# A change to a kernel

A Trainium2 kernel in Tile. Each change is traced through the code before it is run; then its result is given, and at the end why.

## The inputs

From the reference program:

~~~python
kernel_name = 'mk_macaron_d1_jaxref_r8_1e36f4'
~~~

The reference program's inputs, by name, type and shape:

~~~text
L0_attn_x: float32 [8, 512, 128]
L0_attn_Q: float32 [16, 64, 128]
L0_attn_K: float32 [16, 64, 128]
L0_attn_VO: float32 [16, 128, 128]
L0_ffn_qweights: int32 [6, 128, 128]
L0_ffn_scales: float32 [6, 128, 8]
L0_ffn_biases: float32 [6, 128]
L0_ffn_lora_a: float32 [6, 32, 128]
L0_ffn_lora_b: float32 [6, 128, 32]
L0_ffn_ln_gamma: float32 [3, 128]
L0_ffn_ln_beta: float32 [3, 128]
~~~

## The kernel

This version passes the check below.

~~~python
import math
from contextlib import ExitStack
import concourse.bass as bass
import concourse.tile as tile
from concourse import mybir
from concourse.bass import ts
from concourse.masks import make_identity
from concourse._compat import with_exitstack
F32 = mybir.dt.float32
I32 = mybir.dt.int32
AF = mybir.ActivationFunctionType
ALU = mybir.AluOpType
AX = mybir.AxisListType
@with_exitstack
def kernel_body(
    ctx: ExitStack,
    tc: tile.TileContext,
    x: bass.AP,
    wq: bass.AP,
    wk: bass.AP,
    vo: bass.AP,
    qweights: bass.AP,
    scales: bass.AP,
    biases: bass.AP,
    lora_a: bass.AP,
    lora_b: bass.AP,
    ln_gamma: bass.AP,
    ln_beta: bass.AP,
    out: bass.AP,
):
    nc = tc.nc
    B, T, D = x.shape
    H, R, _ = wq.shape
    NL = qweights.shape[0]
    NB = NL // 2
    NG = scales.shape[2]
    GROUP = D // NG
    LR = lora_a.shape[1]
    P = 128
    NC = T // P
    Q4 = P // 32
    EPS = 1e-5
    HP = H // 2
    SUP = 32.0
    assert 2 * R == P and H % 2 == 0
    assert D == P and T == NC * P == 512
    const = ctx.enter_context(tc.tile_pool(name="const", bufs=1))
    work = ctx.enter_context(tc.tile_pool(name="work", bufs=3))
    small = ctx.enter_context(tc.tile_pool(name="small", bufs=8))
    class Psum:
        def __init__(self):
            self.names, self.stack = ["start", "attention", "end"], ExitStack()
        def next(self):
            self.stack.close()
            self.tile = self.stack.enter_context(tc.tile_pool(
                name=f"psum_{self.names.pop(0)}", bufs=1, space=bass.MemoryType.PSUM,
                reuse_waits="tile",
            )).tile
    psum = Psum()
    psum.next()
    ctx.callback(psum.stack.close)
    def bank(name, tag):
        if tag == "scores":
            p = psum.tile([P, 2, NC, P], F32, tag=tag, name=name, bufs=2)
            return p[:, 0]
        return psum.tile([P, NC, P], F32, tag=tag, name=name, bufs=1)
    ident = const.tile([P, P], F32, name="ident")
    make_identity(nc, ident)
    mhalf = const.tile([P, NC], F32, name="mhalf")
    nc.gpsimd.memset(mhalf, -0.5)
    sts = const.tile([P, 6, NC, 9], F32, name="sts")
    nc.gpsimd.memset(sts, 0.0)
    nc.gpsimd.memset(sts[:, :, :, 8:9], D * EPS)
    dummy = const.tile([P, 4], F32, name="dummy")
    nc.gpsimd.memset(dummy, 0.0)
    xs = [const.tile([P, NC, D], F32, name=f"x{b}") for b in range(B)]
    def load_x(b, c0=0, c1=NC):
        nc.sync.dma_start(
            out=xs[b][:, c0:c1, :], in_=x[b].rearrange("(p c) d -> p c d", c=NC)[:, c0:c1, :]
        )
    G = 3
    q_i = work.tile([P, 8, D], I32, tag="v", name="q_i", bufs=3)
    qk_sb = work.tile([P, 2, HP, D], F32, tag="eT", name="qk_sb", bufs=3)
    q_sb, k_sb = qk_sb[:, 0, :, :], qk_sb[:, 1, :, :]
    sc = const.tile([P, NL, NG], F32, name="sc")
    la = [const.tile([LR, G, D], F32, name=f"la{i}") for i in range(2)]
    lb = [const.tile([P, G, LR], F32, name=f"lb{i}") for i in range(2)]
    bias_rows = const.tile([NL, D], F32, name="bias_rows")
    gb_rows = const.tile([2 * NB, D], F32, name="gb_rows")
    bias_bc = const.tile([P, NB, D], F32, name="bias_bc")
    vo_sb = const.tile([P, H, D], F32, name="vo_sb")
    def load_q(l0, l1, queue):
        queue.dma_start(
            out=q_i[:, l0:l1, :], in_=qweights.rearrange("l o d -> o l d")[:, l0:l1, :]
        )
    def load_la(i, queue):
        queue.dma_start(out=la[i], in_=lora_a.rearrange("l r d -> r l d")[:, G * i : G * i + G, :])
    def load_lb(i):
        nc.sync.dma_start(
            out=lb[i], in_=lora_b.rearrange("l o r -> o l r")[:, G * i : G * i + G, :]
        )
    def load_projections(g0, g1):
        for dst, src in ((q_sb, wq), (k_sb, wk)):
            nc.sync.dma_start(
                out=dst[:, g0:g1, :],
                in_=src.rearrange("(g two) r d -> (two r) g d", two=2)[:, g0:g1, :],
            )
    load_lb(0)
    load_q(0, 1, nc.scalar)
    load_x(0, 0, 2)
    nc.scalar.dma_start(out=sc, in_=scales.rearrange("l o g -> o l g"))
    load_la(0, nc.scalar)
    nc.sync.dma_start(out=bias_rows, in_=biases)
    load_x(0, 2, NC)
    load_q(1, G, nc.scalar)
    load_lb(1)
    nc.sync.dma_start(out=gb_rows[0:NB, :], in_=ln_gamma)
    nc.sync.dma_start(out=gb_rows[NB : 2 * NB, :], in_=ln_beta)
    load_la(1, nc.sync)
    load_q(G, NL, nc.sync)
    load_projections(0, 1)
    load_x(1)
    load_projections(1, HP)
    load_x(2)
    nc.sync.dma_start(
        out=bias_bc,
        in_=biases.rearrange("(k two) d -> two k d", two=2)[0].partition_broadcast(P),
    )
    nc.sync.dma_start(out=vo_sb, in_=vo.rearrange("h d e -> d h e"))
    for b in range(3, B):
        load_x(b)
    tasks = []
    def at(t, fn, *args):
        tasks.append((t, len(tasks), fn, args))
    def run_tasks():
        for _, _, fn, args in sorted(tasks, key=lambda x: x[:2]):
            fn(*args)
        tasks.clear()
    block = nc.cur_bb.bb.instructions
    begin = len(block)
    def table(fn):
        nc.scalar.activation(dummy[:, 0:1], dummy[:, 1:2], fn)
    warm = {}
    def busy(n):
        for _ in range(n):
            nc.tensor.transpose(warm["p"], ident, ident)
    def idle_bank(tag):
        if tag == "scores":
            p = psum.tile([P, 2, T], F32, tag=tag, name=f"warm_{tag}", bufs=2)
            warm["p"] = p[:, 0, :P]
        else:
            warm["p"] = bank(f"warm_{tag}", tag)[:, 0, :]
    cols = const.tile([P, NL], F32, name="cols")
    gb = const.tile([P, 2 * NB], F32, name="gb")
    def columns(rows, dst):
        n = rows.shape[0]
        pt = bank(f"pt_cols{n}_{dst is gb}", "acc1")
        nc.tensor.transpose(pt[:, 0, :n], rows, ident[:n, :n])
        return lambda: nc.scalar.copy(dst, pt[:, 0, :n])
    sc75 = const.tile([P, NL, NG], F32, name="sc75")
    w = [const.tile([P, G, NG, GROUP], F32, name=f"w{i}") for i in range(2)]
    lbT = [const.tile([LR, G, P], F32, name=f"lbT{i}") for i in range(2)]
    wT = const.tile([P, NL, P], F32, name="wT")
    nat = const.tile([P, 2, P], F32, name="nat")
    def dequantized(l0, l1):
        i, n = l0 // G, l1 - l0
        nc.vector.scalar_tensor_tensor(
            w[i][:, l0 - G * i : l1 - G * i],
            q_i[:, l0:l1, :].rearrange("p l (g k) -> p l g k", k=GROUP), -7.5,
            sc75[:, l0:l1, :].unsqueeze(3).to_broadcast([P, n, NG, GROUP]), ALU.add, ALU.mult,
        )
    def lora_turn(i):
        pt = bank(f"pt_lb{i}", f"acc{i}")
        for l in range(G):
            nc.tensor.transpose(pt[:LR, l, :], lb[i][:, l, :], ident)
        return lambda: nc.scalar.copy(lbT[i], pt[:LR, :G, :])
    def weights(l0, l1, tag):
        i, n = l0 // G, l1 - l0
        pt = bank(f"pt_w{l0}", tag)
        for l in range(n):
            nc.tensor.matmul(
                pt[:, l, :], lhsT=w[i].rearrange("p l g k -> p l (g k)")[:, l0 - G * i + l, :],
                rhs=ident, is_transpose=True, start=l == 0, stop=False,
            )
        for l in range(n):
            nc.tensor.matmul(
                pt[:, l, :], lhsT=la[i][:, l0 - G * i + l, :], rhs=lbT[i][:, l0 - G * i + l, :],
                start=False, stop=l == n - 1,
            )
        return lambda: nc.scalar.copy(wT[:, l0:l1, :], pt[:, :n, :])
    wX = {}
    def natural(m, tag):
        pt = bank(f"pt_nat{m}", tag)
        nc.tensor.transpose(pt[:, 0, :], wT[:, 2 * m + 1, :], ident)
        return lambda: nc.scalar.copy(nat[:, m, :], pt[:, 0, :])
    def multiplied(ks, m, tag):
        pt = bank(f"pt_x{ks[0]}{m}", tag)
        x = const.tile([P, len(ks), P], F32, name=f"wx{ks[0]}{m}")
        for i, k in enumerate(ks):
            nc.tensor.matmul(
                pt[:, i, :], lhsT=nat[:, m, :], rhs=wT[:, 2 * k, :], start=True, stop=True
            )
            wX[k, m] = x[:, i, :]
        return lambda: nc.scalar.copy(x, pt[:, : len(ks), :])
    col = [cols[:, l : l + 1] for l in range(NL)]
    consts = [
        {k: const.tile([P, 1], F32, name=f"const{known}{k}") for k in range(known + 1, NB + 1)}
        for known in range(2)
    ]
    def constants(tag):
        pt = bank("pt_const", tag)
        for i, (k, m) in enumerate(((2, 1), (1, 0), (2, 0))):
            nc.tensor.matmul(
                pt[:, 0, i : i + 1], lhsT=wT[:, 2 * k, :], rhs=col[2 * m + 1],
                start=i == 0, stop=i == 2,
            )
        def keep():
            for i, (known, k, b) in enumerate(((1, 2, col[4]), (0, 1, col[2]), (0, 2, consts[1][2]))):
                nc.scalar.activation(consts[known][k], pt[:, 0, i : i + 1], AF.Identity, bias=b)
            nc.gpsimd.tensor_tensor(consts[1][3], col[3], col[5], ALU.add)
            nc.gpsimd.tensor_tensor(consts[0][3], consts[1][3], col[1], ALU.add)
        return keep
    def lay(t, t_keep, fn, *args):
        kept = []
        at(t, lambda: kept.append(fn(*args)))
        at(t_keep, lambda: kept[0]())
    qT_w = const.tile([P, HP, P], F32, name="qT_w")
    kT_w = const.tile([P, HP, P], F32, name="kT_w")
    def projection_weights(src, dst, g0, g1, scale, tag, t, t_keep):
        kept = []
        def turn():
            kept.append(bank(f"pt_{tag}{g0}", tag))
            for g in range(g0, g1):
                nc.tensor.transpose(kept[0][:, g - g0, :], src[:, g, :], ident)
        at(t, turn)
        at(t_keep, lambda: nc.scalar.mul(dst[:, g0:g1, :], kept[0][:, : g1 - g0, :], scale))
    def far_projection_weights():
        p = psum.tile([P, 2, T], F32, tag="scores", name="pt_far", bufs=2)
        p = p.rearrange("p i (g d) -> p i g d", d=P)
        for i, src in enumerate((q_sb, k_sb)):
            for g in range(NC):
                nc.tensor.transpose(p[:, i, g, :], src[:, NC + g, :], ident)
        def keep():
            nc.scalar.mul(qT_w[:, NC:, :], p[:, 0], 1.0 / math.sqrt(D))
            nc.scalar.copy(kT_w[:, NC:, :], p[:, 1])
        return keep
    def transposed(src, name, tag):
        n = src.shape[1]
        p = bank(name, tag)
        for c in range(n):
            nc.tensor.transpose(p[:, c, :], src[:, c, :], ident)
        return p[:, :n, :]
    norms = []
    class Norm:
        def __init__(self, src, name, tag):
            self.src, self.name, self.tag = src, name, tag
        def stats(self):
            n = self.n = self.src.shape[1]
            norms.append(self.name)
            st = sts[:, NC + len(norms) % 2]
            self.mv = small.tile([P, NC, 2], F32, tag="mv", name=f"mv_{self.name}")
            for c in range(n):
                nc.vector.bn_stats(out=st[:, c, 0:6], in_=self.src[:, c, :])
            for c in range(n):
                nc.vector.bn_aggr(out=self.mv[:, c, :], in_=st[:, c, :])
        def root(self):
            n = self.n
            self.rstd = rstd = small.tile([P, NC], F32, tag="rstd", name=f"rstd_{self.name}")
            nc.gpsimd.tensor_tensor(rstd[:, :n], self.mv[:, :n, 1], mhalf[:, :n], ALU.pow)
        def scale(self):
            z = work.tile([P, NC, D], F32, tag="z", name=f"z_{self.name}")
            for c in range(self.n):
                nc.vector.tensor_scalar(
                    z[:, c, :], self.src[:, c, :], self.mv[:, c, 0:1],
                    self.rstd[:, c : c + 1],
                    ALU.subtract, ALU.mult,
                )
            self.z = z[:, : self.n, :]
        def turn(self):
            self.p = transposed(self.z, f"p_{self.name}", self.tag)
    hTs = {}
    class Block:
        def __init__(self, f, k, b, tag):
            self.k, self.b, self.tag, self.name = k, b, tag, f"{f}_{k}_{b}"
        def first(self):
            self.py = bank(f"py{self.name}", self.tag)
            for c in range(NC):
                nc.tensor.matmul(
                    self.py[:, c, :], lhsT=hTs[self.b][:, c, :], rhs=wT[:, 2 * self.k, :],
                    start=True, stop=True,
                )
        def biased(self):
            y = work.tile([P, NC, D], F32, tag="y", name=f"y{self.name}", bufs=2)
            nc.vector.tensor_tensor(
                y, self.py, bias_bc[:, self.k, :].unsqueeze(1).to_broadcast([P, NC, D]), ALU.add
            )
            self.norm = Norm(y, self.name, self.tag)
            self.norm.stats()
        def root(self):
            self.norm.root()
        def scale(self):
            self.norm.scale()
        def turn(self):
            self.norm.turn()
        def gelu(self):
            k = self.k
            self.aT = work.tile([P, NC, P], F32, tag="aT", name=f"aT{self.name}", bufs=2)
            nc.scalar.activation(
                self.aT, self.norm.p, AF.Gelu,
                bias=gb[:, NB + k : NB + k + 1], scale=gb[:, k : k + 1],
            )
        def second(self):
            self.po = bank(f"po{self.name}", self.tag)
            nc.tensor.matmul(
                self.po, lhsT=wT[:, 2 * self.k + 1, :], rhs=self.aT, start=True, stop=True
            )
        def add(self):
            i = 2 * self.k + 1
            nc.vector.scalar_tensor_tensor(
                hTs[self.b], self.po, cols[:, i : i + 1], hTs[self.b], ALU.add, ALU.add
            )
    def ffn_start(n, f, b):
        hTs[b] = work.tile([P, NC, P], F32, tag="hT", name=f"hT{f}_{b}", bufs=3)
        nc.scalar.copy(hTs[b], n.p)
    def ffn_add(f, b, tag):
        ph = transposed(hTs[b], f"ph{f}_{b}", tag)
        nc.vector.scalar_tensor_tensor(xs[b], ph, 0.5, xs[b], ALU.mult, ALU.add)
        if f == 1:
            store(b)
    class Part:
        def __init__(self, f, b, c, banks, known):
            self.b, self.c, self.banks, self.known = b, c, banks, known
            self.name = f"{f}_{b}_{c}"
            self.g = {}
        y = property(lambda self: self.banks[self.c][0])
        p = property(lambda self: self.banks[self.c][1])
        def x(self):
            return xs[self.b][:, self.c, :]
        def stats(self, k=None):
            self.src = self.x() if k is None else self.y[:, k, :]
            nc.vector.bn_stats(out=sts[:, self.c, 0, 0:6], in_=self.src)
        def mean(self):
            self.mv = small.tile([P, 2], F32, tag="pmv", name=f"pmv{self.name}")
            nc.vector.bn_aggr(out=self.mv, in_=sts[:, self.c, 0, :])
        def root(self):
            self.rstd = small.tile([P, 1], F32, tag="prstd", name=f"prstd{self.name}")
            nc.gpsimd.tensor_tensor(self.rstd, self.mv[:, 1:2], mhalf[:, 0:1], ALU.pow)
        def scale(self):
            self.z = work.tile([P, D], F32, tag="pz", name=f"pz{self.name}", bufs=4)
            nc.vector.tensor_scalar(
                self.z, self.src, self.mv[:, 0:1], self.rstd, ALU.subtract, ALU.mult
            )
        def turn(self):
            nc.tensor.transpose(self.p[0], self.z, ident)
        def new_h(self):
            self.h = work.tile([P, P], F32, tag="ph", name=f"ph{self.name}", bufs=8)
            return self.h
        def start(self):
            nc.scalar.copy(self.new_h(), self.p[0])
        def to_y(self, k, lhsT, rhs, end=False, turn=None):
            nc.tensor.matmul(
                self.y[:, k, :] if isinstance(k, int) else self.y[:, k[0] : k[1], :],
                lhsT=lhsT, rhs=rhs, is_transpose=turn, start=bool(k == 0 and turn), stop=end,
                skip_group_check=True,
            )
        def bias(self, k):
            b = col[2 * k] if k <= self.known else consts[self.known][k]
            self.to_y(k, b.to_broadcast([P, P]), ident, turn=True)
        def input(self, k, k1=None):
            if k == NB:
                self.to_y(k, self.h, ident, turn=True)
            elif k1 is None:
                self.to_y(k, self.h, wT[:, 2 * k, :], end=k <= self.known)
            else:
                self.to_y((k, k1), self.h, wT[:, 2 * k : 2 * k1 - 1 : 2, :])
        def of_block(self, k, m):
            self.to_y(
                k, self.g[m], wX[k, m] if k < NB else wT[:, 2 * m + 1, :],
                end=m == min(k, NB) - 1,
            )
        def gelu(self, k):
            self.g[k] = work.tile([P, P], F32, tag="pg", name=f"pg{k}_{self.name}", bufs=8)
            nc.scalar.activation(
                self.g[k], self.p[0], AF.Gelu,
                bias=gb[:, NB + k : NB + k + 1], scale=gb[:, k : k + 1],
            )
        def second(self, k):
            nc.tensor.matmul(
                self.p[1], lhsT=wT[:, 2 * k + 1, :], rhs=self.g[k], start=True, stop=True
            )
        def second_add(self, k):
            h = self.h
            nc.vector.scalar_tensor_tensor(
                self.new_h(), self.p[1], col[2 * k + 1], h, ALU.add, ALU.add
            )
        def attended(self):
            nc.vector.tensor_tensor(self.x(), self.x(), self.p[0], ALU.add)
        def sum(self, out_=None):
            nc.vector.scalar_tensor_tensor(
                self.x() if out_ is None else out_, self.y[:, NB, :], 0.5, self.x(),
                ALU.mult, ALU.add,
            )
    def part_banks(f, tags=("g0", "g1")):
        ys = [bank(f"py{f}_{i}", f"y{i}") for i in range(NC)]
        p = [bank(f"pp{f}_{i}", tag) for i, tag in enumerate(tags)]
        return [(ys[i], [p[i % 2][:, 2 * (i // 2) + j, :] for j in range(2)]) for i in range(NC)]
    NORMS = tuple(
        (fn + x, fn, *(k if fn in ("stats", "gelu") else ()))
        for x, k in (("n", ()), ("0", (0,)), ("1", (1,)), ("2", (2,)), ("a", ()))
        for fn in ("stats", "mean", "root", "scale", "turn", "gelu")
    )
    def lay_parts(f, b, known, t0, times, banks, steps):
        parts = [Part(f, b, c, banks, known) for c in range(NC)]
        for m in parts:
            for name, fn, *args in NORMS + steps:
                if name in times:
                    at(t0 + times[name][m.c], getattr(m, fn), *args)
        return parts
    def exp_again():
        table(AF.Exp)
    TURNS = B * HP // 2
    class Unit:
        def __init__(self, f, b):
            self.f, self.b, self.tag = f, b, f"g{f}"
            self.n = Norm(xs[b], f"n{f}_{b}", self.tag)
        def lay_start(self, times, tag=None):
            if tag:
                self.tag = self.n.tag = tag
            for at_n, (fn, *args) in zip(times, (
                (self.n.stats,), (self.n.root,), (self.n.scale,), (self.n.turn,),
                (ffn_start, self.n, self.f, self.b),
            )):
                at(at_n, fn, *args)
        def lay_blocks(self, s, i, other={}):
            for k in range(NB):
                m = Block(self.f, k, self.b, self.tag)
                for x, fn in zip(other.get(("first", k)) or T_FIRST[s % 4][i], (
                    m.first, m.biased, m.root, m.scale
                )):
                    at(s * SUP + x, fn)
                s += 1
                for x, fn in zip(other.get(("second", k)) or (
                    17.65 + 0.1 * i, 22.0 + 0.1 * i, 26.0, 25.4 + 0.8 * i, 26.3 + 0.8 * i
                ), (m.turn, m.gelu, exp_again, m.second, m.add)):
                    if x:
                        at(s * SUP + x, fn)
            at(
                s * SUP + other.get("end", 31.5 if s % 4 == 0 else 28.8),
                ffn_add, self.f, self.b, self.tag,
            )
    xTs, accs = {}, {}
    def lay_attn_input(b, t):
        n = Norm(xs[b], f"an{b}", "g0")
        def keep():
            xTs[b] = work.tile([P, NC, P], F32, tag="xT", name=f"axT{b}", bufs=2)
            nc.scalar.copy(xTs[b], n.p)
        at(t - SUP + 29.3, n.stats)
        at(t + 0.2, n.root)
        at(t + 4.7, n.scale)
        at(t + 17.65, n.turn)
        at(t + 17.8, keep)
    TIMES = (
        (
            (0.2, 1.6, 3.8, 5.2, 9.0, 9.1, 12.4, 13.5),
            (1.15, 2.3, 4.9, 6.1, 10.0, 11.2, 13.3, 15.1),
            (2.4, 3.75, 5.9, 7.25, 11.3, 12.7, 13.4, 15.17),
            (3.8, 5.15, 7.3, 8.65, 11.35, 13.0, 13.6, 15.4),
            (4.0, 5.4, 7.4, 8.75, 13.1, 13.2, 15.45, 15.5),
            (8.6, 8.7, 8.8, 8.9, 13.1, 13.2, 15.16, 15.6),
            (10.1, 11.6, 12.6, 12.7, 15.2, 15.3, 15.5, 16.0),
        ),
        (
            (0.2, 1.05, 5.35, 6.2, 10.5, 11.35, 15.65, 16.5),
            (1.15, 2.3, 6.3, 7.45, 11.45, 12.6, 16.6, 17.75),
            (2.4, 3.8, 7.6, 9.0, 12.7, 14.1, 17.9, 19.3),
            (3.9, 5.3, 8.65, 10.3, 14.15, 15.4, 20.1, 20.6),
            (4.0, 5.4, 9.2, 10.4, 14.2, 15.5, 20.15, 20.65),
            (5.3, 5.9, 10.4, 11.0, 15.5, 16.1, 20.7, 21.3),
            (8.7, 10.4, 14.2, 15.5, 18.9, 20.5, 21.9, 23.2),
        ),
    )
    T_EARLY, T_LATE = (28.9, 29.7, 32.3, 35.6), (31.4, 32.0, 33.8, 36.0)
    T_FIRST = (
        (T_EARLY, None), (T_EARLY, (24.2, 25.0, 26.8, 35.5)), (None, T_EARLY),
        ((25.5, 26.5, 28.5, 35.5), T_EARLY), (T_EARLY, T_LATE),
    )
    class Pair:
        def __init__(self, n):
            self.n, self.b, self.g = n, n // HP, n % HP
            self.name = f"{self.b}_{self.g}"
            self.last = n == B * HP - 1
        def qk_tile(self):
            self.qk = work.tile([P, 2, T], F32, tag="qk", name=f"qk{self.name}", bufs=2)
        def project(self, i, tag):
            if i == 0:
                self.qk_tile()
            self.pg = bank(f"p{'qk'[i]}{self.name}", tag)
            nc.tensor.matmul(
                self.pg, lhsT=(qT_w, kT_w)[i][:, self.g, :], rhs=xTs[self.b],
                start=True, stop=True,
            )
            pg = self.pg
            return lambda: nc.scalar.copy(self.qk[:, i, :], pg.rearrange("p c q -> p (c q)"))
        def lay_project(self, i, tag, t, t_keep):
            done = []
            at(t, lambda: done.append(self.project(i, tag)))
            at(t_keep, lambda: done[0]())
        def project_both(self):
            self.qk_tile()
            self.pg = psum.tile([P, 2, T], F32, tag="scores", name=f"pqk{self.name}", bufs=2)
            for i in range(2):
                nc.tensor.matmul(
                    self.pg[:, i, :], lhsT=(qT_w, kT_w)[i][:, self.g, :], rhs=xTs[self.b],
                    start=True, stop=True,
                )
        def keep_both(self):
            nc.scalar.copy(self.qk, self.pg)
        def project_part(self, j, c0, c1, p):
            nc.tensor.matmul(
                p, lhsT=(qT_w, kT_w)[j][:, self.g, :], rhs=xTs[self.b][:, c0:c1, :],
                start=True, stop=True,
            )
        def keep_part(self, j, c0, c1, p):
            nc.scalar.copy(self.qk[:, j, c0 * P : c1 * P].rearrange("p (c q) -> p c q", q=P), p)
        def v_tile(self):
            self.v = work.tile([P, NC, 2, D], F32, tag="v", name=f"v{self.name}", bufs=3)
        def value(self, p, c):
            nc.tensor.matmul(
                p, lhsT=xTs[self.b][:, c, :], rhs=vo_sb[:, 2 * self.g : 2 * self.g + 2, :],
                start=True, stop=True,
            )
        def values(self):
            self.v_tile()
            self.pv = psum.tile([P, NC, 2, D], F32, tag="scores", name=f"pv{self.name}", bufs=2)
            for c in range(NC):
                self.value(self.pv[:, c, :, :], c)
        def keep_values(self):
            for c in (0, NC // 2):
                nc.scalar.copy(self.v[:, c : c + NC // 2], self.pv[:, c : c + NC // 2])
        def lay_half_values(self, i, tag, t, t_keep):
            p = []
            def products():
                if i == 0:
                    self.v_tile()
                p.append(bank(f"pv{self.name}_{i}", tag))
                for c in range(2):
                    self.value(p[0][:, 2 * c : 2 * c + 2, :], 2 * i + c)
            at(t, products)
            at(t_keep, lambda: nc.scalar.copy(
                self.v[:, 2 * i : 2 * i + 2, :, :].rearrange("p c h d -> p (c h) d"), p[0]
            ))
        def scores(self, c):
            if c == 0:
                self.nm = small.tile([P, NC, 2], F32, tag="nm", name=f"nm{self.name}")
                self.den = small.tile([P, NC, 2], F32, tag="den", name=f"den{self.name}")
                self.rden = small.tile([P, NC, 2], F32, tag="rden", name=f"rden{self.name}")
                self.ps, self.e = {}, {}
            ps = psum.tile([P, 2, T], F32, tag="scores", name=f"ps{self.name}_{c}", bufs=2)
            for j in range(2):
                rows = slice(j * R, (j + 1) * R)
                nc.tensor.matmul(
                    ps[:, j, :], lhsT=self.qk[rows, 0, ts(c, P)], rhs=self.qk[rows, 1, :],
                    start=True, stop=True,
                )
            self.ps[c] = ps
        def maxima(self, c):
            nc.vector.tensor_reduce(self.nm[:, c, :], self.ps[c], AX.X, ALU.max, negate=True)
        def exps(self, c):
            e = work.tile([P, 2, T], F32, tag="e", name=f"e{self.name}_{c}", bufs=4)
            for j in range(2):
                nc.scalar.activation(
                    e[:, j, :], self.ps[c][:, j, :], AF.Exp,
                    bias=self.nm[:, c, j : j + 1], accum_out=self.den[:, c, j : j + 1],
                )
            self.e[c] = e
        def inverse(self, c):
            nc.vector.reciprocal(self.rden[:, c, :], self.den[:, c, :])
        def divide(self, c, j, engine):
            e, r = self.e[c][:, j, :], self.rden[:, c, j : j + 1]
            if engine == "pool":
                nc.gpsimd.tensor_scalar(e, e, r, None, ALU.mult)
            else:
                nc.scalar.activation(e, e, AF.Copy, scale=r)
        def turn(self, c):
            if self.last:
                nc.vector.transpose(
                    self.half_tr(c // 2)[:, :, :, c % 2, :],
                    self.e[c].rearrange("p h (k j r) -> p j (h k) r", j=Q4, r=32),
                )
                return
            if c == 0:
                self.tr = work.tile(
                    [P, Q4, 2 * NC, NC, 32], F32, tag="tr", name=f"tr{self.name}", bufs=2
                )
            nc.vector.transpose(
                self.tr[:, :, :, c, :],
                self.e[c].rearrange("p h (k j r) -> p j (h k) r", j=Q4, r=32),
            )
        def half(self, tag, name):
            h = work.tile(
                [P, Q4, 2 * NC, P], F32, tag=tag, name=f"{name}{self.name}", bufs=3 - (tag == "tr")
            )
            return h.rearrange("p j a q -> p (j a q)")[:, : Q4 * 2 * NC * P // 2]
        def half_tr(self, h):
            if not hasattr(self, "trs"):
                self.trs = {}
            if h not in self.trs:
                self.trs[h] = self.half(("tr", "eT")[h], f"tr{h}_").rearrange(
                    "p (j a c r) -> p j a c r", j=Q4, a=2 * NC, c=2
                )
            return self.trs[h]
        def exchange_halves(self):
            self.eTs = []
            for h in range(2):
                self.eTs.append(self.half(("eT", "tr")[h], f"eT{h}_").rearrange(
                    "p (i a q) -> p i a q", i=Q4, a=2 * NC
                ))
                for n in range(Q4 * Q4):
                    i = n % Q4
                    j = (i + n // Q4) % Q4
                    queue = nc.scalar if i % 2 else nc.sync
                    queue.dma_start(
                        out=self.eTs[h][32 * j : 32 * (j + 1), i, :, :].rearrange(
                            "p a q -> p (a q)"
                        ),
                        in_=self.trs[h][32 * i : 32 * (i + 1), j, :, :, :].rearrange(
                            "p a c r -> p (a c r)"
                        ),
                    )
        def attend_half(self, h, p, j, k):
            nc.tensor.matmul(
                p, lhsT=self.v[:, k, j, :], rhs=self.eTs[h][:, :, j * NC + k, :],
                start=j == 0 and k == 0, stop=j == 1 and k == NC - 1,
            )
        def exchange(self):
            self.eT = work.tile(
                [P, Q4, 2 * NC, P], F32, tag="eT", name=f"eT{self.name}", bufs=3
            )
            for s in range(Q4):
                for i in range(Q4):
                    j = (i + s) % Q4
                    nc.sync.dma_start(
                        out=self.eT[32 * j : 32 * (j + 1), i, :, :].rearrange("p a q -> p (a q)"),
                        in_=self.tr[32 * i : 32 * (i + 1), j, :, :, :].rearrange(
                            "p a c r -> p (a c r)"
                        ),
                    )
        def attend(self, j, k, tiles):
            first = self.g == 0 and j == 0 and k == 0
            if first:
                accs[self.b] = [
                    psum.tile([P, T], F32, tag=f"acc{i}", name=f"acc{i}_{self.b}", bufs=1)
                    for i in range(2)
                ]
            end = k == NC - 1 and self.g == HP - (2 if self.b == B - 1 else 1)
            for i in range(tiles):
                rows = slice(i * P // tiles, (i + 1) * P // tiles)
                nc.tensor.matmul(
                    accs[self.b][i], lhsT=self.v[rows, k, j, :],
                    rhs=self.eT[rows, :, j * NC + k, :], start=first,
                    stop=end and (j == 1 or i == 1)
                    or self.b == B - 1 and i == 1 and self.g == HP - 3 and j == 0 and k == NC - 1,
                )
    def by_chunks(p, n=NC):
        return p.rearrange("p (i c q) -> p i c q", i=Q4, q=32)
    def attn_copy(b, a):
        a.append(work.tile([P, T], F32, tag="y", name=f"a{b}", bufs=2))
        nc.scalar.copy(a[0], accs[b][1])
    def attn_add(b, a):
        oT = work.tile([P, NC, P], F32, tag="oT", name=f"oT{b}", bufs=2)
        nc.vector.tensor_tensor(
            oT.rearrange("p c (i q) -> p i c q", q=32), by_chunks(accs[b][0]), by_chunks(a[0]),
            ALU.add,
        )
        def turn():
            po = transposed(oT, f"pot{b}", "acc1")
            nc.vector.tensor_tensor(xs[b], xs[b], po, ALU.add)
        return turn
    def lay_other_sum(b, times):
        a = work.tile([P, NC, P], F32, tag="oT", name=f"other{b}", bufs=2)
        by_query = a.rearrange("p c (i q) -> p i c q", q=32)
        p = []
        for t, fn in zip(times, (
            lambda: nc.scalar.copy(by_query, by_chunks(accs[b][1])),
            lambda: nc.vector.tensor_tensor(by_query, by_query, by_chunks(accs[b][0]), ALU.add),
            lambda: p.append(transposed(a, f"pother{b}", "g0")),
            lambda: nc.vector.tensor_tensor(xs[b], xs[b], p[0], ALU.add),
        )):
            at(t, fn)
    pairs = [Pair(n) for n in range(B * HP)]
    def lay_turn(s):
        t = s * SUP
        two = pairs[2 * s : 2 * s + 2]
        last = s == TURNS - 1
        for x in range(2 * NC):
            m, c = two[x // NC], x % NC
            early = last and x > NC + 1
            T_SCORES, T_MAX, T_EXP, T_INV, T_POOL, T_ACT, T_TURN = TIMES[s > 0]
            at(t + (T_SCORES[x] if x != 1 or s % 4 != 3 else 2.0), m.scores, c)
            at(t + T_MAX[x], m.maxima, c)
            at(t + (T_EXP[x] if not early else 17.9 + 1.4 * (c - 2)), m.exps, c)
            at(t + (T_INV[x] if not early else 20.1 + 1.2 * (c - 2)), m.inverse, c)
            at(t + (T_POOL[x] if not early else 20.2 + 1.2 * (c - 2)), m.divide, c, 0, "pool")
            late = s % 4 == 3 and x == 2 * NC - 1 and not last
            ta = T_ACT[x] if not late else 23.7
            at(t + (ta if not early else 20.3 + 1.25 * (c - 2)), m.divide, c, 1, "act" if s or x != 2 * NC - 1 else "pool")
            u = 21.5 + 1.3 * (c - 2) if early else T_TURN[x] if not late else 27.15
            if last and x in (2, 3):
                u = 11.4 + 1.15 * (x - 2)
            at(t + u, m.turn, c)
        at(t + (12.58 if last else 16.4 if s else 13.8), two[0].exchange)
        if last:
            at(t + 22.9, two[1].exchange_halves)
        else:
            at(t + (24.5 if s % 4 != 3 else 27.2), two[1].exchange)
        if not last:
            a, b = pairs[2 * s + 2], pairs[2 * s + 3]
            for m, u, d in ((a, 21.9, 23.6), (b, 27.0, 28.7)) if s else ():
                at(t + u, m.project_both)
                at(t + d, m.keep_both)
            if not s:
                a.lay_project(0, "acc0", 12.6, 15.15)
                a.lay_project(1, "acc1", 15.0, 15.42)
                at(t + 15.06, b.project_both)
                at(t + 18.0, b.keep_both)
        if s:
            at(t + (23.6 if not last else 19.6), two[0].values)
            at(t + (25.3 if not last else 20.4), two[0].keep_values)
        u, d = (20.2, 22.0) if last else (29.7, 31.4)
        if s:
            at(t + u, two[1].values)
            at(t + d, two[1].keep_values)
        else:
            two[1].lay_half_values(0, "acc0", 15.05, 18.1)
            two[1].lay_half_values(1, "acc1", 15.75, 18.2)
        if s:
            a, b = pairs[2 * s - 2], pairs[2 * s - 1]
            for m, j, u in ((a, 0, 1.9), (a, 1, 7.1), (b, 0, 12.2)):
                for k in range(NC):
                    at(t + u + 0.43 * k, m.attend, j, k, 2)
            for k in range(NC):
                u = 31.8 if k == NC - 1 and s % 4 in (1, 3) and not last else 18.5 + 0.43 * k
                at(t + u, b.attend, 1, k, 1)
        if s and s % (HP // 2) == 0:
            r = s // (HP // 2) - 1
            done, a = [], []
            at(t + 17.85, attn_copy, r, a)
            at(t + 24.4, lambda: done.append(attn_add(r, a)))
            at(t + 28.75, lambda: done[0]())
    def store(b):
        nc.sync.dma_start(out=out[b].rearrange("(p c) d -> p c d", c=NC), in_=xs[b])
    START = {
        "statsn": (3.84, 3.65, 5.09, 5.28),
        "meann": (4.14, 4.03, 5.47, 5.58),
        "rootn": (4.76, 4.21, 5.65, 6.20),
        "scalen": (5.66, 4.82, 6.33, 6.81),
        "turnn": (6.04, 5.36, 7.14, 7.36),
        "start": (6.36, 5.71, 7.46, 7.71),
        "bias0": (6.43, 6.54, 9.11, 7.47),
        "y0": (6.67, 6.91, 9.22, 8.22),
        "stats0": (7.13, 7.51, 9.68, 8.68),
        "mean0": (7.43, 8.15, 9.98, 9.27),
        "root0": (7.61, 8.33, 10.16, 9.45),
        "scale0": (8.23, 8.94, 10.77, 10.06),
        "turn0": (9.00, 9.45, 11.27, 11.61),
        "gelu0": (9.34, 9.89, 11.59, 11.94),
        "bias1": (8.78, 9.56, 11.97, 11.86),
        "second": (9.83, 11.38, 12.08, 12.84),
        "sadd": (10.39, 11.93, 12.54, 13.47),
        "y1": (11.03, 12.37, 13.08, 13.91),
        "stats1": (11.49, 12.87, 13.80, 14.51),
        "mean1": (11.79, 13.39, 14.10, 14.81),
        "root1": (11.97, 13.57, 14.28, 14.99),
        "scale1": (13.06, 14.18, 14.89, 15.60),
        "turn1": (13.74, 14.78, 15.44, 16.41),
        "gelu1": (14.06, 15.10, 15.76, 16.73),
        "bias2": (14.15, 14.89, 15.33, 16.06),
        "in2": (13.50, 15.00, 15.83, 16.17),
        "y2": (14.55, 15.59, 16.52, 17.44),
        "stats2": (15.22, 16.05, 16.98, 17.90),
        "mean2": (15.52, 16.35, 17.50, 18.20),
        "root2": (15.70, 16.53, 17.68, 18.38),
        "scale2": (16.43, 17.17, 18.29, 18.99),
        "turn2": (17.22, 17.67, 19.07, 19.54),
        "gelu2": (17.54, 17.99, 19.39, 19.86),
        "bias3": (16.87, 18.36, 19.18, 20.12),
        "in3": (17.33, 17.78, 18.73, 19.43),
        "o31": (16.98, 17.89, 18.84, 19.65),
        "o32": (18.13, 18.48, 19.88, 20.35),
        "sum": (18.62, 19.51, 20.34, 21.13),
        "statsa": (19.32, 19.95, 20.94, 21.57),
        "meana": (19.84, 20.25, 21.46, 22.03),
        "roota": (20.02, 20.57, 21.64, 22.21),
        "scalea": (20.67, 21.76, 22.25, 22.82),
        "turna": (21.06, 22.16, 22.64, 23.21),
        "keep": (21.38, 22.53, 22.96, 23.53),
        "k": (21.69, 22.84, 23.32, 23.84),
        "kk": (22.68, 23.30, 23.78, 24.30),
        "sc75": 4.28, "w0": 4.50, "w12": 6.00, "w345": 7.70, "cols": 5.87, "colsk": 6.19,
        "gb": 7.25, "gbk": 7.61, "lbA": 4.00, "lbAk": 4.52, "lbB": 8.46, "lbBk": 8.98, "wt0": 5.04,
        "wt0k": 5.56, "wt12": 7.58, "wt12k": 8.42, "wt345": 10.06, "wt345k": 11.23, "nat3": 11.75,
        "nat3a": 12.29, "x21": 12.61, "x21k": 13.07, "cst": 13.31, "cstk": 13.57, "qt": 8.89,
        "qtk": 9.69, "kt": 9.67, "ktk": 10.24, "q": 21.92, "qk": 22.38,
    }
    T0 = -24.57
    t = {k: T0 + v for k, v in START.items() if isinstance(v, float)}
    at(T0 + 0.1, table, AF.Gelu)
    at(T0 + 1.4, idle_bank, "acc0")
    at(T0 + 1.5, busy, 10)
    at(t["sc75"], lambda: nc.vector.tensor_scalar(sc75, sc, 1.0 / 7.5, None, ALU.mult))
    at(t["w0"], dequantized, 0, 1)
    at(t["w12"], dequantized, 1, G)
    at(t["w345"], dequantized, G, NL)
    lay(t["cols"], t["colsk"], columns, bias_rows, cols)
    lay(t["gb"], t["gbk"], columns, gb_rows, gb)
    lay(t["lbA"], t["lbAk"], lora_turn, 0)
    lay(t["lbB"], t["lbBk"], lora_turn, 1)
    lay(t["wt0"], t["wt0k"], weights, 0, 1, "acc1")
    lay(t["wt12"], t["wt12k"], weights, 1, G, "acc0")
    lay(t["wt345"], t["wt345k"], weights, G, NL, "acc0")
    lay(t["cst"], t["cstk"], constants, "acc1")
    lay(t["nat3"], t["nat3a"], natural, 1, "acc1")
    lay(t["x21"], t["x21k"], multiplied, (2,), 1, "acc0")
    for ta, tb, src, dst, g0, g1, scale, tag in (
        (t["qt"], t["qtk"], q_sb, qT_w, 0, 1, 1.0 / math.sqrt(D), "acc0"),
        (t["kt"], t["ktk"], k_sb, kT_w, 0, 1, 1.0, "acc1"),
        (0.4, 0.6, q_sb, qT_w, 1, 4, 1.0 / math.sqrt(D), "acc1"),
        (1.4, 5.2, k_sb, kT_w, 1, 4, 1.0, "g1"),
    ):
        projection_weights(src, dst, g0, g1, scale, tag, ta, tb)
    lay(15.8, 17.9, far_projection_weights)
    lay(2 * SUP + 20.3, 2 * SUP + 21.4, natural, 0, "scores")
    lay(3 * SUP + 20.3, 3 * SUP + 21.4, multiplied, (1, 2), 0, "scores")
    banks = []
    at(T0 + 2.8, lambda: banks.extend(part_banks(0)))
    xTs[0] = work.tile([P, NC, P], F32, tag="xT", name="axT0", bufs=2)
    pairs[0].qk_tile()
    for m in lay_parts(0, 0, 1, T0, START, banks, (
        ("start", "start"), ("bias0", "bias", 0), ("y0", "input", 0),
        ("bias1", "bias", 1), ("second", "second", 0), ("sadd", "second_add", 0),
        ("y1", "input", 1), ("bias2", "bias", 2), ("in2", "input", 2), ("y2", "of_block", 2, 1),
        ("bias3", "bias", 3), ("in3", "input", 3), ("o31", "of_block", 3, 1),
        ("o32", "of_block", 3, 2), ("sum", "sum"),
    )):
        c = m.c
        at(T0 + START["keep"][c], lambda m=m: nc.scalar.copy(xTs[0][:, m.c, :], m.p[0]))
        for j, name in ((1, "k"), (0, "q")):
            if j == 1 or c == 0:
                ta, tb = (START[name + x] for x in ("", "k"))
                at(T0 + (ta[c] if j else ta), lambda m=m, j=j: pairs[0].project_part(
                    j, m.c, m.c + 1, m.y[:, j : j + 1, :]
                ))
                at(T0 + (tb[c] if j else tb), lambda m=m, j=j: pairs[0].keep_part(
                    j, m.c, m.c + 1, m.y[:, j : j + 1, :]
                ))
    rest = []
    at(-0.15, lambda: rest.append(bank("pq_rest", "acc1")[:, 1:, :]))
    at(-0.1, lambda: pairs[0].project_part(0, 1, NC, rest[0]))
    at(-0.05, lambda: pairs[0].keep_part(0, 1, NC, rest[0]))
    at(0.0, psum.next)
    at(0.01, table, AF.Exp)
    at(0.3, idle_bank, "acc0")
    pairs[1].lay_project(0, "acc1", 5.3, 7.0)
    pairs[1].lay_project(1, "g1", 5.6, 8.3)
    pairs[0].lay_half_values(0, "acc1", 9.6, 11.5)
    pairs[0].lay_half_values(1, "acc1", 12.5, 13.15)
    for s in range(TURNS):
        lay_turn(s)
    m = Unit(0, 1)
    m.lay_start((-0.9, -0.85, -0.6, 1.95, 5.3), "g0")
    m.lay_blocks(-1, 0, {
        ("first", 0): (38.6, 39.9, 40.7, 45.5), ("second", 0): (13.65, 15.5, 15.55, 15.85, 15.9),
        ("first", 1): (17.66, 21.7, 22.7, 35.6), ("first", 2): T_FIRST[1][0],
    })
    m = Unit(0, 2)
    m.lay_start((-0.8, -0.5, 6.2, 9.5, 9.5), "g1")
    m.lay_blocks(0, 1, {
        ("first", 0): (10.3, 15.8, 16.5, 36.2), ("first", 1): T_LATE, ("first", 2): T_LATE,
    })
    Q = HP // 2
    for b in range(B):
        if b:
            lay_attn_input(b, (b * Q - 1) * SUP)
        if b > 2:
            s = (b - 1) * Q - 1
            t = s * SUP
            m = Unit(0, b)
            m.lay_start((t - 5.0, t + 1.1, t + 16.58, t + 20.3, t + 20.7))
            m.lay_blocks(s, 0)
        if b < B - 1:
            s = (b + 1) * Q + 1
            t = s * SUP
            m = Unit(1, b)
            m.lay_start((t + 0.1, t + 1.1, t + 4.7, t + 17.65, t + 17.85))
            m.lay_blocks(s, 1, {
                ("second", 1): (17.75, 21.8, None, 43.2, 43.3),
                ("first", 2): (44.4, 45.45, 46.0, 46.4),
                ("second", 2): (27.80, 27.90, None, 30.44, 32.75),
                "end": 33.56,
            } if b == B - 2 else {})
    t = TURNS * SUP
    a, b = pairs[-2:]
    for i in range(2 * NC):
        at(t + 10.0 + 0.43 * i, a.attend, i // NC, i % NC, 1)
    lay_other_sum(B - 1, (t - SUP + 21.6, t + 13.5, t + 22.0, t + 22.1))
    at(t + 13.51, psum.next)
    end_sums = []
    at(t + 13.52, lambda: end_sums.extend(
        bank(f"sum{h}", f"sum{h}")[:, :2, :].rearrange("p c q -> p (c q)") for h in range(2)
    ))
    for i in range(2 * NC):
        at(t + 20.0 + 0.43 * i, lambda i=i: b.attend_half(0, end_sums[0], i // NC, i % NC))
    E = t + 30.0
    END = {
        "oT": (0.20, 0.40, 3.86, 4.21),
        "pot": (0.97, 0.86, 4.30, 4.83),
        "xadd": (1.50, 1.17, 4.61, 5.24),
        "statsn": (2.02, 1.83, 5.05, 5.84),
        "meann": (2.32, 2.21, 5.57, 6.22),
        "rootn": (2.94, 2.39, 5.75, 6.40),
        "scalen": (3.55, 3.00, 6.38, 7.01),
        "turnn": (4.19, 3.65, 7.09, 7.39),
        "bias": (3.76, 5.16, 4.41, 5.80),
        "start": (4.61, 4.06, 7.40, 7.70),
        "y0": (4.94, 5.59, 7.71, 8.01),
        "stats0": (5.65, 6.03, 8.65, 8.84),
        "mean0": (6.30, 6.65, 9.03, 9.81),
        "root0": (6.95, 7.50, 9.21, 9.99),
        "scale0": (7.99, 8.32, 9.89, 10.60),
        "turn0": (8.66, 8.76, 10.33, 11.04),
        "gelu0": (8.97, 9.32, 10.64, 11.35),
        "in12": (9.30, 8.87, 10.44, 11.36),
        "y1": (9.73, 9.95, 11.15, 11.84),
        "stats1": (10.22, 10.41, 11.57, 12.26),
        "mean1": (10.93, 11.01, 12.09, 12.78),
        "root1": (11.11, 11.66, 12.27, 12.96),
        "scale1": (11.76, 12.45, 12.88, 13.57),
        "turn1": (12.73, 13.11, 13.53, 14.07),
        "gelu1": (13.04, 13.41, 13.84, 14.38),
        "o20": (12.52, 13.21, 13.86, 14.61),
        "y2": (13.64, 14.18, 14.39, 14.93),
        "stats2": (14.06, 14.60, 14.81, 15.56),
        "mean2": (14.36, 15.00, 15.11, 16.12),
        "root2": (14.54, 15.18, 15.73, 16.30),
        "scale2": (15.19, 15.79, 16.34, 16.91),
        "turn2": (15.68, 16.23, 16.78, 17.35),
        "gelu2": (15.99, 16.54, 17.09, 17.66),
        "in3": (12.41, 15.36, 13.43, 14.82),
        "o30": (12.20, 12.89, 15.47, 15.14),
        "o31": (15.79, 16.34, 16.89, 17.46),
        "o32": (16.55, 17.10, 17.67, 18.15),
        "sum": (17.24, 17.57, 18.09, 18.57),
        "attend": (0.00, 0.43, 1.07, 1.50, 1.93, 2.36, 2.79, 3.22),
    }
    oT = [work.tile([P, P], F32, tag="ph", name=f"oT{B - 1}_{c}", bufs=8) for c in range(NC)]
    for c in range(NC):
        at(E + END["oT"][c], lambda c=c: nc.scalar.copy(
            oT[c].rearrange("p (i q) -> p i q", q=32),
            by_chunks(end_sums[c // 2], 2)[:, :, c % 2, :],
        ))
    for i in range(2 * NC):
        at(E + END["attend"][i], lambda i=i: b.attend_half(1, end_sums[1], i // NC, i % NC))
    end_banks = []
    at(E + 0.41, lambda: end_banks.extend(part_banks(1, ("g0", "sum0"))))
    for m in lay_parts(1, B - 1, 0, E, END, end_banks, (
        ("xadd", "attended"), ("start", "start"), ("y0", "input", 0), ("in12", "input", 1, NB),
        ("y1", "of_block", 1, 0), ("o20", "of_block", 2, 0), ("y2", "of_block", 2, 1),
        ("in3", "input", 3), ("o30", "of_block", 3, 0), ("o31", "of_block", 3, 1),
        ("o32", "of_block", 3, 2),
    )):
        c = m.c
        for k in range(NB + 1):
            at(E + END["bias"][c], m.bias, k)
        y = work.tile([P, D], F32, tag="ph", name=f"end{c}", bufs=8)
        queue = nc.scalar if c % 2 else nc.sync
        at(E + END["pot"][c], lambda m=m: nc.tensor.transpose(m.p[0], oT[m.c], ident))
        at(E + END["sum"][c], m.sum, y)
        at(E + END["sum"][c] + 0.4, lambda c=c, y=y, queue=queue: queue.dma_start(
            out=out[B - 1].rearrange("(p c) d -> p c d", c=NC)[:, c, :], in_=y
        ))
    run_tasks()
    end = len(block)
    before = {}
    for i in list(block)[begin:end]:
        if i.engine in before:
            tc.add_manual_dep(
                i, before[i.engine],
                mybir.DependencyInfo(mybir.DependencyClass.NoSync, mybir.DependencyReason.DATA),
                reason="order of the tasks",
            )
        before[i.engine] = i.name
_INS = [
    "L0_attn_x",
    "L0_attn_Q",
    "L0_attn_K",
    "L0_attn_VO",
    "L0_ffn_qweights",
    "L0_ffn_scales",
    "L0_ffn_biases",
    "L0_ffn_lora_a",
    "L0_ffn_lora_b",
    "L0_ffn_ln_gamma",
    "L0_ffn_ln_beta",
]
def kernel(**inputs):
    import numpy as _np
    import concourse.bacc as _bacc
    import concourse.tile as _tile
    from concourse import mybir as _mybir
    from concourse.bass_utils import run_bass_kernel_spmd as _run
    nc = _bacc.Bacc("TRN2", target_bir_lowering=False, num_devices=1)
    arrays, args = {}, []
    for name in _INS:
        a = _np.ascontiguousarray(inputs[name])
        arrays[f"in_{name}_dram"] = a
        args.append(
            nc.dram_tensor(
                f"in_{name}_dram", a.shape, _mybir.dt.from_np(a.dtype), kind="ExternalInput"
            ).ap()
        )
    shape = inputs["L0_attn_x"].shape
    args.append(nc.dram_tensor("out_0_dram", shape, F32, kind="ExternalOutput").ap())
    with _tile.TileContext(nc) as tc:
        kernel_body(tc, *args)
    r = _run(nc, [arrays], core_ids=[0])
    return r.results[0]["out_0_dram"]
~~~

## The check

Each version is built for the chip and then run in the instruction-level simulator with its race detector on. The run must end, and the outputs must be finite and agree with the reference within bounds. A version can fail by a data race, a semaphore race, a deadlock, NaN or inf, wrong values, a read of memory that it has not written, or a refusal by the build. The simulator fills memory that was never written with NaN and refuses most reads of bytes that still belong to an earlier tile. Tile gives a tile its slot at its first write; tiles of one tag take their slots in the order in which the code first writes them, while other ready work may be reordered; a deadlock over slots is found when the kernel is built.

## Change 1, to the kernel above

~~~diff
--- before.py
+++ after.py
@@ -632,19 +632,20 @@
                 p, lhsT=self.v[:, k, j, :], rhs=self.eTs[h][:, :, j * NC + k, :],
                 start=j == 0 and k == 0, stop=j == 1 and k == NC - 1,
             )
-        def exchange(self):
-            self.eT = work.tile(
-                [P, Q4, 2 * NC, P], F32, tag="eT", name=f"eT{self.name}", bufs=3
-            )
-            for s in range(Q4):
-                for i in range(Q4):
-                    j = (i + s) % Q4
-                    nc.sync.dma_start(
-                        out=self.eT[32 * j : 32 * (j + 1), i, :, :].rearrange("p a q -> p (a q)"),
-                        in_=self.tr[32 * i : 32 * (i + 1), j, :, :, :].rearrange(
-                            "p a c r -> p (a c r)"
-                        ),
-                    )
+        def exchange(self, queue=nc.sync, steps=range(Q4 * Q4)):
+            if steps[0] == 0:
+                self.eT = work.tile(
+                    [P, Q4, 2 * NC, P], F32, tag="eT", name=f"eT{self.name}", bufs=3
+                )
+            for n in steps:
+                i = n % Q4
+                j = (i + n // Q4) % Q4
+                queue.dma_start(
+                    out=self.eT[32 * j : 32 * (j + 1), i, :, :].rearrange("p a q -> p (a q)"),
+                    in_=self.tr[32 * i : 32 * (i + 1), j, :, :, :].rearrange(
+                        "p a c r -> p (a c r)"
+                    ),
+                )
         def attend(self, j, k, tiles):
             first = self.g == 0 and j == 0 and k == 0
             if first:
@@ -659,7 +660,7 @@
                     accs[self.b][i], lhsT=self.v[rows, k, j, :],
                     rhs=self.eT[rows, :, j * NC + k, :], start=first,
                     stop=end and (j == 1 or i == 1)
-                    or self.b == B - 1 and i == 1 and self.g == HP - 3 and j == 0 and k == NC - 1,
+                    or self.b == B - 1 and i == 1 and self.g == HP - 3 and j == 1 and k == 1,
                 )
     def by_chunks(p, n=NC):
         return p.rearrange("p (i c q) -> p i c q", i=Q4, q=32)
@@ -688,6 +689,7 @@
         )):
             at(t, fn)
     pairs = [Pair(n) for n in range(B * HP)]
+    EX = (17.92, 20.36)
     def lay_turn(s):
         t = s * SUP
         two = pairs[2 * s : 2 * s + 2]
@@ -703,15 +705,18 @@
             at(t + (T_POOL[x] if not early else 20.2 + 1.2 * (c - 2)), m.divide, c, 0, "pool")
             late = s % 4 == 3 and x == 2 * NC - 1 and not last
             ta = T_ACT[x] if not late else 23.7
-            at(t + (ta if not early else 20.3 + 1.25 * (c - 2)), m.divide, c, 1, "act" if s or x != 2 * NC - 1 else "pool")
+            at(t + (ta if not early else 20.3 + 0.05 * (c - 2)), m.divide, c, 1, "act" if s or x != 2 * NC - 1 else "pool")
             u = 21.5 + 1.3 * (c - 2) if early else T_TURN[x] if not late else 27.15
             if last and x in (2, 3):
                 u = 11.4 + 1.15 * (x - 2)
             at(t + u, m.turn, c)
-        at(t + (12.58 if last else 16.4 if s else 13.8), two[0].exchange)
         if last:
+            at(t + 12.58, two[0].exchange, nc.sync, range(13))
+            at(t + EX[0], two[0].exchange, nc.scalar, range(13, 14))
+            at(t + EX[1], two[0].exchange, nc.scalar, range(14, 16))
             at(t + 22.9, two[1].exchange_halves)
         else:
+            at(t + (16.4 if s else 13.8), two[0].exchange)
             at(t + (24.5 if s % 4 != 3 else 27.2), two[1].exchange)
         if not last:
             a, b = pairs[2 * s + 2], pairs[2 * s + 3]
@@ -738,7 +743,9 @@
             for m, j, u in ((a, 0, 1.9), (a, 1, 7.1), (b, 0, 12.2)):
                 for k in range(NC):
                     at(t + u + 0.43 * k, m.attend, j, k, 2)
-            for k in range(NC):
+            for k in range(2) if last else ():
+                at(t + T_SCORES[2 * NC - 1] - 0.02 + 0.005 * k, b.attend, 1, k, 2)
+            for k in range(2 if last else 0, NC):
                 u = 31.8 if k == NC - 1 and s % 4 in (1, 3) and not last else 18.5 + 0.43 * k
                 at(t + u, b.attend, 1, k, 1)
         if s and s % (HP // 2) == 0:
~~~

### Trace

1. The diff, hunk by hunk.
 - `exchange` takes `queue` and `steps`; it touches `self.eT` (tag "eT", bufs 3), `self.tr`, and the DMA queues.
 - `attend`: the `stop` for accumulator i=1 of the last batch moves from j=0, k=3 to j=1, k=1 (tags acc0, acc1).
 - `EX = (17.92, 20.36)` is new.
 - In `lay_turn`, the time of the ACT `divide(c, 1)` of an `early` chunk changes from `20.3 + 1.25 * (c - 2)` to `20.3 + 0.05 * (c - 2)`; it touches `e` and `rden`.
 - The last turn's `two[0].exchange` is split into 13 DMAs on sync, and 1 and 2 on scalar.
 - In the last turn, `b.attend(1, k)` for k=0,1 goes to 16.48 and 16.485 with `tiles` 2; k=2,3 stay at one tile.

2. The new index in `exchange`: `i = n % Q4`, `j = (i + n // Q4) % Q4`. For n=0: i=0, j=0. For n=5: i=1, j=2 (old s=1, i=1, j=2). For n=13: i=1, j=(1+3)%4=0. For n=15: i=3, j=2. The 16 pairs are the old ones in the old order. For ordinary turns the default `range(16)` has `steps[0] == 0`, so the tile is made there.

3. Is `eT` made before the scalar parts? The call with `range(13)` is at 12.58 and has `steps[0] == 0`. The later calls, at 17.92 (13) and 20.36 (14, 15), use the same `self.eT`. 13+1+2 = 16 DMAs, each to a distinct block [32j.., i], so no two writes overlap. The source `tr` is written by `turn` at 8.7, 10.4, 11.4 and 12.55, all before 12.58. The Trainium skill states that DMAs through one engine or queue are not ordered in completion, so an order must come from semaphores. The reads in `a.attend` at t+10 of the following turn come after all 16 in code order, and Tile tracks those dependencies. This closes.

4. Do slots of tag "eT" jam? First writes in order: eT of pair N-2 at 12.58, `trs[1]` of the last pair at its turn for c=2 (21.5), `eTs[0]` at 22.9. The slot for `trs[1]` comes from pair N-4, whose last `attend` is at about 8.4; the one for `eTs[0]` from pair N-3, whose last `attend` is at 18.5+1.29=19.79. Both precede the request in code, and the scalar DMAs in between need only `tr` and a slot already held. No cycle.

5. The accumulators. In the last turn b is pair 2s-1 = B*HP-3, so g=HP-3. For j=0 (12.2 to 13.49) tiles=2. Now j=1, k=0 and k=1 run with tiles=2 at 16.48 and 16.485 (`T_SCORES[7]` is 16.5), and k=2,3 at 19.36 and 19.79 with tiles=1. The last write to `accs[B-1][1]` is therefore j=1, k=1, and `j == 1 and k == 1` puts `stop` there. Does anyone write it later? Pair N-2 uses `attend(..., 1)`, i=0 only; the last pair uses `attend_half` on other banks. `lay_other_sum` copies acc1 at 21.6, after 16.485. Each product is still counted once: two halves of 64 rows over acc0 and acc1, summed later.

6. Operands of the moved `attend`: v and eT of pair N-3 were already read by its j=0 matmuls at 12.2, which take `self.eT[rows, :, k, :]` over all rows and all i. The j=1 columns come from the same 16 DMAs, laid out in the previous turn. The two row halves write different banks, as the skill's warning about row tiles sharing a bank requires. This closes.

7. The moved divide. `early = last and x > NC + 1` means x=6 and x=7, so c=2 and c=3 of the last pair. The lines laid for them:
 - `exps`: `17.9 + 1.4 * (c - 2)` gives 17.9 and 19.3.
 - `inverse`: `20.1 + 1.2 * (c - 2)` gives 20.1 and 21.3; this line is untouched.
 - pool divide: `20.2 + 1.2 * (c - 2)` gives 20.2 and 21.4.
 - ACT divide: now 20.3 and 20.35 (formerly 20.3 and 21.55).
 - `turn`: 21.5 and 22.8.

8. Does c=3 still read a written reciprocal? `divide` reads `self.rden[:, c, j : j + 1]`, here `rden[:, 3, 1:2]`. Its only writer is `nc.vector.reciprocal(self.rden[:, c, :], self.den[:, c, :])` with c=3, at 21.3. `run_tasks` sorts by time and emits instructions in that order, so the ACT divide at 20.35 is emitted before the reciprocal at 21.3. Tile derives dependencies from that code order: the read finds no earlier write of those bytes, and the reciprocal becomes a later write that must wait for the read. Nothing makes the divide wait for the right value.

9. Could another write cover column 3? `inverse(0)`, `inverse(1)` and `inverse(2)` write only columns 0, 1 and 2 of the `[P, NC, 2]` tile, and there is no memset of `rden`. The tile has had its slot since `inverse(0)`. With tag "rden" in `small` (bufs 8) and one tile per pair, the last pair's slot was used by a pair eight earlier, so column 3 holds that pair's bytes, or unwritten bytes. For c=2, 20.3 follows 20.1, so that chunk is sound. The fault is c=3 alone, and it follows from the emission order, not from timing.

10. Does anything stop the run sooner? The engine order keeps ACT divide(3) ahead of the DMAs at 20.36 and waits on nothing later than `exps` at 19.3, so there is no cycle. The reciprocal reads `den` and only waits for ACT; the pool divide at 21.4 follows it. The race detector sees an ordered read-then-write pair. The operand is a legal [P,1] SBUF scale.

11. Weighing: the exchange split and the accumulator change close. The ACT divide of chunk 3 in the last pair certainly reads `rden[:, 3, 1]` before its reciprocal. The simulator refuses most reads of bytes that still belong to an earlier tile, this scale read among them, so the read itself is met first, before wrong values or NaN could reach the output. The forecast is a failure by a read of memory this tile never wrote.

Verdict before the run: it reads memory that it has not written, or goes out of bounds (chance of passing: 3 in 100).

### Result

The version read memory that it had not written, or went out of bounds.

~~~text
RuntimeError: Attempt to read data for sbuf tensor rden7_7_8319 (id: 1133) accessed memory that's potentially conflicting with
  - rden6_7_7432 (line 556, id: 1023)
~~~

## Trying a fix

Steps 8 and 9 found it: `rden7_7_8319` (id 1133) is the last pair's tile, `rden6_7_7432` (line 556, id 1023) its slot's owner eight pairs earlier. The reciprocal must precede the ACT divide; moving `inverse` keeps the divide ahead of the scalar DMAs, as the change wants.

~~~diff
--- before.py
+++ after.py
@@ -702,5 +702,5 @@
             at(t + T_MAX[x], m.maxima, c)
             at(t + (T_EXP[x] if not early else 17.9 + 1.4 * (c - 2)), m.exps, c)
-            at(t + (T_INV[x] if not early else 20.1 + 1.2 * (c - 2)), m.inverse, c)
+            at(t + (T_INV[x] if not early else 20.1 + 0.05 * (c - 2)), m.inverse, c)
             at(t + (T_POOL[x] if not early else 20.2 + 1.2 * (c - 2)), m.divide, c, 0, "pool")
             late = s % 4 == 3 and x == 2 * NC - 1 and not last
~~~

For c=3 the order becomes `exps` at 19.3, `inverse` at 20.15, ACT divide at 20.35, pool divide at 21.4 and `turn` at 22.8, so every read follows its write. `inverse(0)` still makes the first write of `rden`, so slot order is unchanged. The reciprocal now stands before `turn(1)` at 20.5 on VectorE and waits only for an earlier ACT instruction. The split exchange over two queues, which the first fault may have hidden, is the remaining risk. Chance of passing: 90 in 100.

The patched version passed the check.

The patched version passed, without a run on a chip. The patch cures the fault: `inverse(3)` at 20.15 is emitted before the divide at 20.35. Nothing of the change is given up, but the reciprocal now stands before `turn(1)` at 20.5. "Ahead of the scalar DMAs" is too wide: blocks 14 and 15 follow at 20.36, but block 13 is issued at 17.92. No run tested the moved `attend` alone.

## Why change 1 failed

The rule is that `run_tasks` emits by sorted time and Tile takes dependencies from that order, so a read emitted before the write meant for it does not wait for that write. In the kernel before the change the ACT divide of chunk 3 stood at 21.55, after its reciprocal at 21.3.

A chip would be harmed too, by the code: one head of chunk 3 would be scaled by an older pair's reciprocals (not run).

The trace in hindsight. The forecast was right, and steps 8 and 9 decided it. Step 9 left open "that pair's bytes, or unwritten bytes"; the message settles it for the earlier tile. The patched version keeps the exchange split and the moved `attend`, and its pass agrees with steps 3 to 6. No second fault was named.

To carry over. When a hand-set time of one task is moved in a kernel that emits tasks by sorted time, compare it for every chunk index with the times of the tasks that write what it reads and of those that read what it writes; here c = 2 stayed sound and only c = 3 crossed its reciprocal.
